# A change to a kernel

A Trainium2 kernel in raw Bass. Each change is traced through the code before it is run; then its result is given, and at the end why.

## The kernel

This version passes the check below. Parts that the changes do not touch are left out, as marked.

~~~python
from contextlib import ExitStack
import concourse.bass as bass
from concourse import mybir
F32 = mybir.dt.float32
F32R = mybir.dt.float32r
I32 = mybir.dt.int32
I16 = mybir.dt.int16
ALU = mybir.AluOpType
ACT = mybir.ActivationFunctionType
AX_X = mybir.AxisListType.X
P = 128
EPS = 1e-5
class Pos:
    def __init__(self, k, i=None, step=0):
        self.k, self.i, self.step = k, i, step
    def __add__(self, n):
        return Pos(self.k + n, self.i, self.step)
    def times(self, a, b=0):
        c = a * self.k + b
        return c if self.i is None else self.i * (a * self.step) + c
    def div(self, n):
        assert self.step % n == 0
        return Pos(self.k // n, self.i, self.step // n)
    def mod(self, n):
        assert self.step % n == 0
        return self.k % n
def wait(eng, sem, value):
    if not isinstance(value, int) or value > 0:
        eng.wait_ge(sem, value)
def gnn_moe_kernel(nc, x, src, dst, etype, basis, att, gate_w, root, bias,
                   moe_gate_wT, moe_gate_b, w1T, sb1, rb1, w2T, sb2, rb2, out):
    N, H = x.shape
# ... lines 33 to 39 left out
    NT = N // P + 1
    TAIL = N - P
    NG = NT // 2
    assert N % P and NT == 2 * NG + 1 and NT % 8 == 7
    PW = 2 * P
    NPAIR = (E + R * (PW - 1)) // PW
    ET = 2 * NPAIR
    assert NPAIR % 2 == 1
    ER, EC = 125, E // 125
    ISUB = 120 // NB
    BP = NB * ISUB
# ... lines 51 to 63 stand in the diff
    src_rows = nc.dram_tensor("src_rows", (ET, P), I16, kind="Internal").ap()
    w_dram = [nc.dram_tensor(f"w_dram{l}", (R * ISUB, P, H), F32, kind="Internal").ap() for l in range(2)]
    ctx = ExitStack()
    with ctx:
        base = nc.sbuf_base + (-nc.sbuf_base) % 64
        top = [base]
        def place(name, shape, dt=F32, at=None):
# ... lines 71 to 73 left out
            if at is None:
# ... lines 75 to 80 left out
        ones_lower = sb("ones_lower", [P, PW])
        ones, lower = ones_lower[:, 0:P], ones_lower[:, P:PW]
        before = sb("before", [P, P])
        gatew = [sb(f"gatew{l}", [P, R, H]) for l in range(2)]
        bias_b = [sb(f"bias_b{l}", [P, H]) for l in range(2)]
# ... lines 86 to 89 left out
        dst_slot = sb("dst_slot", [P, ET], I32)
        src_slot = sb("src_slot", [P, ET])
        src_row16 = sb("src_row16", [ET, P], I16)
        scat_slot = sb("scat_slot", [P, ET], I32)
        dups = sb("dups", [P, ET])
        trash_f = sb("trash_f", [P, ET])
        keep = sb("keep", [P, ET])
# ... lines 97 to 120 left out
        fill_rec = sb("fill_rec", [P, ET, 2], I32)
        zeros = sb("zeros", [P, H])
# ... lines 123 to 142 left out
        assert a6 <= a4 and e3 <= a3 <= e4
        late = max(e4, a4)
        top[0] = late
# ... lines 146 to 149 left out
        row_src = sb("row_src", [P, ET * P], I16)
        stage0, s1 = place("stage0", [P, KC, H], at=m_at)
        assert s1 <= top[0]
        xy_at = top[0]
        xin = sb("xin", [P, 4, 2, H])
        yout = sb("yout", [P, 2, 2, H])
        stage_w1, s3 = place("stage_w1", [P, KC, FH], at=xy_at)
        stage_w2, s4 = place("stage_w2", [P, FC, H], at=s3)
        assert s4 <= top[0]
# ... lines 159 to 162 left out
        xn_e = sb("xn_e", [P, 4, H])
        eh, el = sb("eh", [P, 2, H], F32R), sb("el", [P, 2, H], F32R)
        same = sb("same", [P, 2, 2, PW], F32R)
        msg = sb("msg", [P, 4, H])
        stage1, s2 = place("stage1", [P, KC, H], at=xe_at)
        assert s2 <= top[0]
        scratch = sb("scratch", [P, H])
        assert top[0] <= nc.sbuf_usable_end, (top[0], nc.sbuf_usable_end)
        th, tl = (th_a, th_b), (tl_a, tl_b)
        top[0] = late
        xr = sb("xr", [P, 2, QT, H])
        assert top[0] <= root2_end
# ... lines 175 to 194 left out
        pr = sb("pr", [P, QT, NE])
# ... lines 196 to 201 left out
        assert top[0] <= nc.sbuf_usable_end, (top[0], nc.sbuf_usable_end)
        bank = [ctx.enter_context(nc.psum_tensor(f"bank{i}", [P, 512], F32)) for i in range(8)]
        tpb, outb, wb, cnt = bank[0:2], bank[2:4], bank[4:6], bank[6]
        downb = [*wb, *tpb]
        def sem(name):
            return ctx.enter_context(nc.semaphore(name))
# ... lines 208 to 213 left out
        s_zero_rows = sem("trash_rows_zeroed")
# ... lines 215 to 231 left out
        s_norm = sem("tile_normalised")
        s_tp = sem("transposed")
        s_hi = sem("hi_written")
        s_lo = sem("lo_written")
        s_mm = sem("product_done")
# ... lines 237 to 242 stand in the diff
        s_gate = sem("gate_logit")
        s_sig = sem("gate_value")
        s_eh = sem("gated_hi")
        s_el = sem("gated_lo")
        s_scat = [sem(f"scattered{j}") for j in range(2)]
# ... lines 248 to 256 left out
        s_rs = sem("pair_rstd")
# ... lines 258 to 293 left out
        s_dn = sem("down_done")
        s_oe = sem("out_written")
        s_ost = [sem(f"out_stored{i}") for i in range(4)]
        def wait_apart(eng, sem, value):
            wait(eng, sem, value)
# ... lines 299 to 312 stand in the diff
                self.layer = LAYER[phase]
                self.T = t + START[phase]
                self.n = t + NODES_BEFORE[phase]
                self.g = t.div(2)
                self.gg = t.div(2) + (NG + 1) * self.layer
        class Pair:
            def __init__(self, phase, u):
                self.phase, self.u = phase, u
                self.layer = LAYER[phase]
                self.T = START[phase] + 2 * u
                self.U = PAIRS_BEFORE[phase] + u
                self.e = 2 * self.U
                self.two = 2 * (self.U % 2)
                self.own = 1 - u % 2
        def scattered(eng, layer):
            for j in range(2):
                eng.wait_ge(s_scat[j], 16 * NPAIR * (layer + 1))
        def pair_at(phase, u):
            return Pair(phase, u) if 0 <= u < NPAIR else None
        def later(st, ahead):
            if st.t.i is not None:
                return Step(st.phase, st.t + ahead)
# ... lines 335 to 342 stand in the diff
            for t in range(8):
                step(Step(phase, Pos(t)))
# ... lines 345 to 352 stand in the diff
            return st.t.div(2) + CS * st.layer
        def pair_rows(table, g, tiles):
            if tiles == 1:
                return table[TAIL:N, :].rearrange("(p j) d -> p j d", j=1)
            pairs = table[0:2 * P * NG, :].rearrange("(g p j) d -> g p j d", p=P, j=2)
# ... lines 358 to 363 stand in the diff
            for q in range(4):
                group(Pos(q))
            with eng.Fori(1, NQ // 4 - 1) as i:
                for k in range(4):
                    group(Pos(k, i, 4))
            for q in range(NQ - 4, NQ):
                group(Pos(q))
        def tiles_of(q):
            return QLAST if q.i is None and q.k == NQ - 1 else QT
        def missing(q):
            return q.i is None and q.k >= NQ
        block = ctx.enter_context(nc.Block())
        @block.sync
        def _(sp):
            def load_pair(phase, g):
                gg = g + (NG + 1) * LAYER[phase]
                tiles = 1 if g.i is None and g.k == NG else 2
                table = x if phase == SA else y1
                sp.dma_start(xin[:, gg.mod(4), 0:tiles, :], pair_rows(table, g, tiles)).then_inc(s_xin[gg.mod(4)], 16)
            def load_basis(layer, c):
                rows = basis[layer].rearrange("b (s i) o -> (b s) i o", s=ISUB)
                sl = slice(4 * c.k, 4 * c.k + 4) if c.i is None else bass.ds(c.times(4), 4)
                cg = c + CS * layer
                for q in (slice(0, BMAIN), slice(BMAIN, BP)):
                    sp.dma_start(basis_t[q, cg.mod(2), :, :], rows[q, sl, :]).then_inc(s_bin[cg.mod(2)], 16)
            def store_w(layer, u):
                ug = u + CS // 2 * layer
                wait(sp, s_wv, ug.times(2, 2))
                rows = w_dram[layer].rearrange("m (u c j) o -> u j m c o", c=2, j=4)
                for j in range(4):
                    if u.i is None:
                        dst_rows = rows[u.k, j]
                    else:
                        dst_rows = rows[bass.ds(u.times(1), 1), j].rearrange("u m c o -> m (u c) o")
                    sp.dma_start(dst_rows, wevac[32 * j:32 * j + R * ISUB, ug.mod(2), :, :]).then_inc(s_wst[ug.mod(2)], 16)
# ... lines 399 to 411 stand in the diff
                        else:
                            wait(sp, s_tp, st.T.times(1, 2))
                        load_pair(st.phase, st.g + 4)
                    if (st.t.i is not None or st.t.k > 1):
                        store_pair(st.phase, st.g + (-1))
                if c is not None:
                    if st.t.i is not None or st.t.k < 2 * CS - 4:
                        wait(sp, s_w, c.times(1, 1))
                        load_basis(st.layer, st.t.div(2) + 2)
                    if st.t.mod(4) == 3:
                        store_w(st.layer, st.t.div(4))
                if st.t.i is None and st.t.k in (2 * CS - 3, 2 * CS + 1):
                    first, last = (0, EARLY) if st.t.k < 2 * CS else (EARLY, CS)
                    for i in range(2):
                        sp.wait_ge(s_wst[i], 64 * (CS // 4 * st.layer + last // 4))
                    if st.layer:
                        sp.wait_ge(s_mm, C0)
                    rows = slice(4 * first, 4 * last)
                    sp.dma_start(wrl[rows, :, :].bitcast(F32),
                                 w_dram[st.layer].rearrange("m i o -> i m o")[rows]).then_inc(s_wl, 16)
            def store_pair(phase, g):
                gg = g + (NG + 1) * LAYER[phase]
                tiles = 1 if g.i is None and g.k == NG else 2
                n = g.times(2, tiles + NODES_BEFORE[phase])
# ... lines 436 to 451 stand in the diff
                sp.dma_start(t[:], a.rearrange("(p c) -> p c", p=ER)).then_inc(s_edges, 16)
            load_pair(SA, Pos(0))
            sp.dma_start(stage0[:], root[0].rearrange("(k p) o -> p k o", p=P)).then_inc(s_root[0], 16)
            for l in range(2):
                sp.dma_start(bias_b[l][:], bias[l].rearrange("(a d) -> a d", a=1).to_broadcast([P, H])).then_inc(s_small, 16)
                for s in range(R):
                    sp.dma_start(gatew[l][:, s, :], gate_w[l][s].rearrange("d a -> a d").to_broadcast([P, H])).then_inc(s_small, 16)
            for g in range(1, 4):
                load_pair(SA, Pos(g))
            for c in range(2):
                load_basis(0, Pos(c))
# ... lines 463 to 471 stand in the diff
            for c in range(1, FC):
                sp.dma_start(b1[:, c:c + 1], rb1[2 * c - 2:2 * c, :].rearrange("e (f a) -> (e f) a", a=1)).then_inc(s_sm2, 16)
            for i in range(3):
                sp.dma_start(b2[i * NR2:i * NR2 + NE, :], rb2).then_inc(s_sm2, 16)
                sp.dma_start(b2[i * NR2 + NE:(i + 1) * NR2, :], sb2).then_inc(s_sm2, 16)
            walk(sp, SA, step)
            flush_stores(SA)
            for c in range(2):
                load_basis(1, Pos(c))
            walk(sp, SC, step)
            flush_stores(SC)
            load_experts()
            def q_rows(table, q):
                if q.i is None and q.k == NQ - 1:
                    return table[N - QLAST * P:N, :].rearrange("(p j) d -> p j d", j=QLAST)
                groups = table[0:QT * P * (NQ - 1), :].rearrange("(q p j) d -> q p j d", p=P, j=QT)
                if q.i is None:
                    return groups[q.k]
                return groups[bass.ds(q.times(1), 1)].rearrange("q p j d -> p (q j) d")
            def q_tiles(q):
                return QLAST if q.i is None and q.k == NQ - 1 else QT
            def load_group(q):
                if q.i is None and q.k >= NQ:
# ... lines 495 to 497 left out
            def load_z(q):
                n = q_tiles(q)
                wait(sp, s_ost[q.mod(4)], q.div(4).times(16))
# ... lines 501 to 517 left out
            def group(q):
                if q.i is not None or q.k > 0:
# ... lines 520 to 526 left out
        def _(pool):
            pool.memset(ident[:], 0.0).then_inc(s_pool, 1)
            pool.memset(ones[:], 1.0).then_inc(s_pool, 1)
            pool.memset(zeros[:], 0.0).then_inc(s_pool, 1)
# ... lines 531 to 570 left out
            def rstd_of(r, m, mean, var, key, index, done):
                n = r.shape[-1]
                pool.tensor_scalar(r, var, EPS, None, ALU.add).then_inc(key, 1)
# ... lines 574 to 579 left out
            def pair_rstd(g):
                s, n = g.mod(4), 1 if g.i is None and g.k == NG else 2
                wait_apart(pool, s_ag, g.times(2, n))
                rstd_of(rstd[:, s, 0:n], nmr[:, s, 0:n], mv[:, s, 0:n, 0], mv[:, s, 0:n, 1], s_rs,
                        g, s_stat)
            for g in range(4):
                pair_rstd(Pos(g))
# ... lines 587 to 589 left out
            for g in range(4, pairs_done):
                pair_rstd(Pos(g))
# ... lines 592 to 595 left out
            pair_rstd(Pos(pairs_done))
# ... lines 597 to 599 left out
            pair_rstd(Pos(pairs_done + 1))
# ... lines 601 to 603 left out
            turn_g = TURN_AT // 2 + 3
            for g in range(pairs_done + 2, turn_g):
                pair_rstd(Pos(g))
            pool.wait_ge(s_row16, 1)
            pool.dma_start(src_rows, src_row16[:]).then_inc(s_srow, 16)
            pair_rstd(Pos(turn_g))
# ... lines 610 to 612 left out
            pool.dma_start(row_src[:],
                           src_rows.rearrange("(a t) p -> a (t p)", a=1).to_broadcast([P, ET * P])).then_inc(s_srcb, 16)
            def gather(pr):
                for e, t in ((pr.e, 2 * pr.u), (pr.e + 1, 2 * pr.u + 1)):
                    wait(pool, s_xn, e - 5)
                    pool.indirect_dma_start(out=gx[:, e % 6, :], out_offset=None, in_=x if pr.phase == SB else y1,
                                            in_offset=bass.IndirectOffsetOnAxis(ap=dst_slot[:, t:t + 1], axis=0))\
                        .then_inc(s_gx[e % 6], 16)
            def scatter(pr):
# ... lines 622 to 630 stand in the diff
                    pool.wait_ge(s_msg, e + 1)
                    pool.indirect_dma_start(out=y1 if pr.phase == SB else z,
                                            out_offset=bass.IndirectOffsetOnAxis(ap=scat_slot[:, t:t + 1], axis=0),
                                            in_=msg[:, e % 4, :], in_offset=None, compute_op=ALU.add)\
                        .then_inc(s_scat[e % 2], 16)
# ... lines 636 to 639 left out
            def ahead(phase, u):
                a4, a5 = pair_at(phase, u + 4), pair_at(phase, u + 5)
                if a5 and a5.u > 2:
                    gather(a5)
                if phase == SB and a4:
                    edge_root(a4)
            def edges(phase):
                for u in range(NPAIR):
                    if u:
# ... lines 649 to 664 stand in the diff
                ahead(SD, u)
            edges(SD)
            scattered(pool, 1)
            def group(q):
                if not missing(q + 3):
# ... lines 670 to 677 left out
            def add_x(q):
                n = tiles_of(q)
                wait(pool, s_zin[q.mod(4)], q.div(4).times(16, 16))
                wait(pool, s_xr[q.mod(2)], q.div(2).times(16, 16))
                zq = zr[:, q.mod(4), 0:n, :]
                pool.tensor_tensor(zq, zq, xr[:, q.mod(2), 0:n, :], ALU.add).then_inc(s_zx, 1)
# ... lines 684 to 688 left out
            walk_groups(pool, group)
        @block.scalar
        def _(act):
            act.wait_ge(s_root[0], 16)
            act.activation(root1h[:], stage0[:], ACT.Copy).then_inc(s_rooth, 1)
# ... lines 694 to 700 stand in the diff
                wait(act, s_tp, st.T.times(1, 1))
                wait(act, s_mm, st.T.times(1, -1))
                s = st.T.mod(2)
                f = ACT.Relu if st.phase == SC else ACT.Copy
                act.activation(th_a[:, s, :], tpb[s][:], f).then_inc(s_hi, 1)
            def edge_hi(pr):
                for b in range(2):
                    wait(act, s_tp, pr.T + b + 1)
                    wait(act, s_mm, pr.T - 2)
                    act.activation(th[pr.own][:, b, :], tpb[(pr.T + b) % 2][:], ACT.Copy).then_inc(s_hi, 1)
            def edge_xn(pr):
                for e in (pr.e, pr.e + 1):
                    s = e % 4
                    wait(act, s_el, e - 3)
                    if pr.phase == SB:
                        wait(act, s_est, pr.U + 1)
                        act.activation(xn_e[:, s, :], gx[:, e % 6, :], ACT.Identity, bias=enmr[:, s, :],
# ... lines 718 to 723 stand in the diff
                wait(act, s_gate, pr.e + 2)
                act.activation(gate[:, s:s + 2], logit[:, s:s + 2], ACT.Sigmoid).then_inc(s_sig, 1)
                wait(act, s_sig, pr.U + 1)
                if pr.u:
                    wait(act, s_tp, pr.T)
                for j in range(2):
                    act.activation(eh[:, j, :], xn_e[:, s + j, :], ACT.Copy, scale=gate[:, s + j:s + j + 1]).then_inc(s_eh, 1)
            def message(pr, j):
                e = pr.e + j
                wait(act, s_mm, pr.T + j + 1)
                wait(act, s_scat[j], 16 * (pr.U - 1))
                act.activation(msg[:, e % 4, :], outb[(pr.T + j) % 2][:], ACT.Copy).then_inc(s_msg, 1)
            def w_evac(c):
                u = c.div(2)
                wait(act, s_w, c.times(1, 1))
                if c.mod(2) == 0:
                    wait(act, s_wst[u.mod(2)], u.div(2).times(64))
                act.activation(wevac[:, u.mod(2), c.mod(2), :], wb[c.mod(2)][:], ACT.Copy).then_inc(s_wv, 1)
            def w_hi(layer, m):
                act.wait_ge(s_wl, 32 * (layer + 1))
# ... lines 744 to 752 left out
            def pair_step(phase, u):
                a1, a2, a3 = (pair_at(phase, u + n) for n in (1, 2, 3))
                if u > 0:
                    message(Pair(phase, u - 1), 1)
# ... lines 757 to 762 left out
                if u >= 0:
                    message(Pair(phase, u), 0)
                if phase == SD and u >= NPAIR - 5:
                    n = 2 * (u - (NPAIR - 5))
                    expert_hi(n)
                    expert_hi(n + 1)
            def step(st):
                a1, a2 = later(st, 1), later(st, 2)
                lead = lead_in(st)
                if a1:
# ... lines 773 to 778 stand in the diff
                if st.t.i is None:
                    if st.phase == SA and st.t.k == 1:
                        act.wait_ge(s_root[1], 16)
                        act.activation(root2h[:], stage1[:], ACT.Copy).then_inc(s_rooth, 1)
                    if W_SPLIT_AT <= st.t.k < W_SPLIT_AT + R * ISUB // 2:
                        for m in range(2):
                            w_hi(st.layer, 2 * (st.t.k - W_SPLIT_AT) + m)
                if lead:
                    pair_step(*lead)
            norm(Step(SA, Pos(0)))
            norm(Step(SA, Pos(1)))
            hi(Step(SA, Pos(0)))
# ... lines 791 to 797 stand in the diff
                pair_step(SD, u)
            message(Pair(SD, NPAIR - 1), 1)
            scattered(act, 1)
            def q_norm(q):
                n = tiles_of(q)
# ... lines 803 to 814 left out
            def gelu(q, c):
# ... lines 816 to 819 left out
                act.activation(gel[:, u % 2, 0:n], outb[u % 2][:, 0:n], ACT.Gelu,
# ... lines 821 to 869 left out
        def _(pe):
            def product(out_ap, hi_t, lo_t, hi_m, lo_m, ks, start=True, stop=True):
                ks = list(ks)
                for k in ks:
                    for a, b in ((hi_t, hi_m), (lo_t, hi_m), (hi_t, lo_m)):
                        first = start and k == ks[0] and a is hi_t and b is hi_m
                        last = stop and k == ks[-1] and b is lo_m
                        ins = pe.matmul(out_ap, a(k), b(k), start=first, stop=last)
                return ins
            pe.wait_ge(s_const, 1)
            pe.wait_ge(s_cnt, 1)
            pe.matmul(cnt[0:ER, 0:1], before[0:ER, 0:ER], e_scan[:, EC - 1:EC], start=True, stop=True)
            pe.matmul(cnt[:, 1:2], ones[0:ER, :], e_scan[:, EC - 1:EC], start=True, stop=True).then_inc(s_cnt, 1)
# ... lines 883 to 889 stand in the diff
                    if st.t.mod(2) == 0:
                        wait(pe, s_xin[st.gg.mod(4)], st.gg.div(4).times(16, 16))
                    source = xin[:, st.gg.mod(4), st.t.mod(2), :]
                for k in range(KC):
                    ins = pe.transpose(tpb[s][:, k * P:(k + 1) * P], source[:, k * P:(k + 1) * P], ident[:])
                ins.then_inc(s_tp, 1)
            def edge_turn(pr):
                wait(pe, s_same, 2 * pr.U + 2)
                wait(pe, s_el, pr.e + 2)
                for b in range(2):
                    wait(pe, s_lo, pr.T + b - 1)
                    for k in (2 * b, 2 * b + 1):
                        o = tpb[(pr.T + b) % 2][:, (k % 2) * PW:(k % 2 + 1) * PW]
                        for j in range(2):
                            m = same[:, pr.U % 2, j, :]
                            pe.matmul(o, eh[:, j, k * P:(k + 1) * P], m, start=j == 0, stop=False)
                            ins = pe.matmul(o, el[:, j, k * P:(k + 1) * P], m, start=False, stop=j == 1)
                    ins.then_inc(s_tp, 1)
# ... lines 908 to 915 stand in the diff
                product(outb[s][:], lambda k: th_a[:, s, k * P:(k + 1) * P], lambda k: tl_a[:, s, k * P:(k + 1) * P],
                        lambda k: rh[:, k, :], lambda k: rl[:, k, :], range(KC)).then_inc(s_mm, 1)
            def edge_multiply(pr):
                wait(pe, s_lo, pr.T + 2)
                r = pe.value_load(rel[0:1, pr.u:pr.u + 1], min_val=0, max_val=R - 1)
                def w(t):
                    return lambda k: t[:, bass.ds(r * ISUB + k, 1), :].rearrange("p m o -> p (m o)")
                for j in range(2):
# ... lines 924 to 930 stand in the diff
            def w_rows(c, layer):
                wait(pe, s_bin[c.mod(2)], c.div(2).times(32, 32))
                wait(pe, s_wv, c.times(1, -1))
                for j in range(4):
                    ins = pe.matmul(wb[c.mod(2)][32 * j:32 * j + 32, :], att_block[layer][:], basis_t[:, c.mod(2), j, :],
                                    start=True, stop=True, tile_position=(0, 32 * j))
                ins.then_inc(s_w, 1)
            def step(st):
                a1 = later(st, 1)
                lead = lead_in(st)
                if st.phase == SA and st.t.i is None and st.t.k == TURN_AT:
                    pe.wait_ge(s_slots, 2)
                    pe.transpose(bank[7][0:ET, 0:P], src_slot[:], ident[:]).then_inc(s_turned, 1)
                if a1:
                    transpose(a1)
                if lead and lead[1] == -1:
                    edge_turn(Pair(lead[0], 0))
                if st.t.i is None and st.t.k == 0:
                    pe.wait_ge(s_rootl, st.layer + 1)
                multiply(st)
                c = w_step(st)
                if c is not None:
                    w_rows(c, st.layer)
            def pair_step(phase, u):
                a1 = pair_at(phase, u + 1)
                if a1:
                    edge_turn(a1)
                if u == 0:
                    pe.wait_ge(s_wlo, R * ISUB * (LAYER[phase] + 1))
                edge_multiply(Pair(phase, u))
            transpose(Step(SA, Pos(0)))
# ... lines 962 to 967 stand in the diff
                pair_step(SD, u)
            scattered(pe, 1)
            pe.wait_ge(s_ewl, 2 * FC)
            pe.wait_ge(s_qs, 1)
            def q_transpose(q, k):
# ... lines 973 to 981 left out
            def up(q, c):
# ... lines 983 to 988 left out
                product(outb[u % 2][:, 0:n], lambda k: w1h[:, k, c * P:(c + 1) * P], lambda k: w1l[:, k, c * P:(c + 1) * P],
# ... lines 990 to 1027 left out
            def group(q):
                nxt = q + 1
                for c in range(FC):
                    if q.i is not None or q.k or c > 1:
# ... lines 1032 to 1053 left out
        def _(dve):
# ... lines 1055 to 1062 left out
            dve.tensor_tensor_scan(e_scan[:], ones[0:ER, 0:EC], e_zero[:], 0.0, ALU.mult, ALU.add).then_inc(s_cnt, 1)
# ... lines 1064 to 1069 left out
            link(dve.tensor_scalar(n_col[:, 1:2], n_col[:, 0:1], PW - 1, None, ALU.add))
# ... lines 1071 to 1073 left out
            link(dve.tensor_scalar(n_colf[:, 3:4], n_colf[:, 2:3], float(PW), None, ALU.mult))
            link(dve.tensor_tensor(e_f[:, 0, :], e_scan[:], e_zero[:], ALU.subtract))
            link(dve.tensor_scalar(e_f[:, 0, :], e_f[:, 0, :], n_colf[0:ER, 0:1], None, ALU.add))
            link(dve.tensor_tensor(e_f[:, 1, :], e_iota[:], e_f[:, 0, :], ALU.subtract))
            link(dve.tensor_scalar(e_f[:, 1, :], e_f[:, 1, :], n_colf[0:ER, 3:4], None, ALU.add))
            link(dve.tensor_tensor(e_f[:, 2, :], e_f[:, 0, :], e_f[:, 1, :], ALU.subtract))
            link(dve.tensor_tensor(e_f[:, 2, :], e_f[:, 2, :], e_zero[:], ALU.mult))
            link(dve.tensor_tensor(e_i[:, 0, :], e_f[:, 2, :], e_f[:, 1, :], ALU.add))
            dve.tensor_scalar(e_i[:, 1, :], e_i[:, 0, :], P - 1, None, ALU.bitwise_and)
            link(dve.tensor_scalar(e_i[:, 2, :], e_i[:, 0, :], 7, None, ALU.logical_shift_right))
            dve.scalar_tensor_tensor(out=e_pos[:], in0=e_i[:, 1, :], scalar=float(ET), in1=e_i[:, 2, :],
                                     op0=ALU.mult, op1=ALU.add).then_inc(s_pos, 1)
            dve.wait_ge(s_recl, 16 * 2 * R)
            link(dve.tensor_reduce(sub_mask[:], ident[0:BP, 0:BP].rearrange("p (b s) -> p s b", s=ISUB), AX_X, ALU.add))
# ... lines 1088 to 1093 left out
            def pair_stats(st):
                par, j = st.gg.mod(4), st.t.mod(2)
                n = 1 if is_tail(st) else 2
                if j == 0:
                    wait(dve, s_xin[par], st.gg.div(4).times(16, 16))
                dve.bn_stats(bn[:, par, j, :], xin[:, par, j, :]).then_inc(s_bn, 1)
                if j == n - 1:
                    wait_apart(dve, s_bn, st.n.times(1, 1))
                    for i in range(n):
                        dve.bn_aggr(mv[:, par, i, :], bn[:, par, i, :]).then_inc(s_ag, 1)
            def lo(st):
                wait(dve, s_hi, st.T.times(1, 1))
                s = st.T.mod(2)
                if st.phase == SC:
                    ins = dve.scalar_tensor_tensor(out=tl_a[:, s, :], in0=tpb[s][:], scalar=0.0, in1=th_a[:, s, :].bitcast(F32),
                                                   op0=ALU.max, op1=ALU.subtract)
                else:
                    ins = dve.tensor_tensor(tl_a[:, s, :], tpb[s][:], th_a[:, s, :].bitcast(F32), ALU.subtract)
                ins.then_inc(s_lo, 1)
            def edge_turned_lo(pr):
                for b in range(2):
                    wait(dve, s_hi, pr.T + b + 1)
                    dve.tensor_tensor(tl[pr.own][:, b, :], tpb[(pr.T + b) % 2][:], th[pr.own][:, b, :].bitcast(F32),
                                      ALU.subtract).then_inc(s_lo, 1)
# ... lines 1118 to 1128 stand in the diff
                    wait(dve, s_gx[e % 6], 16 * (e // 6 + 1))
                    wait(dve, s_xn, e - 3)
                    dve.bn_stats(ebn[:, s, :], gx[:, e % 6, :]).then_inc(s_ebn, 1)
                for e in (pr.e, pr.e + 1):
                    dve.wait_ge(s_ebn, e + 1)
# ... lines 1134 to 1136 left out
                dve.tensor_scalar(erstd[:, s, 0], emv[:, s, 1], EPS, None, ALU.add).then_inc(s_ers, 1)
# ... lines 1138 to 1142 left out
            def edge_gate(pr):
                r = dve.value_load(rel[0:1, pr.u:pr.u + 1], min_val=0, max_val=R - 1)
                for e in (pr.e, pr.e + 1):
# ... lines 1146 to 1148 left out
                    dve.scalar_tensor_tensor(out=scratch[:], in0=xn_e[:, s, :], scalar=1.0,
                                             in1=gatew[pr.layer][:, bass.ds(r, 1), :].rearrange("p r d -> p (r d)"),
                                             op0=ALU.mult, op1=ALU.mult, accum_out=logit[:, s:s + 1]).then_inc(s_gate, 1)
            def edge_lo(pr):
                for j in range(2):
                    s = pr.two + j
                    dve.wait_ge(s_eh, pr.e + j + 1)
                    dve.scalar_tensor_tensor(out=el[:, j, :], in0=xn_e[:, s, :], scalar=gate[:, s:s + 1],
                                             in1=eh[:, j, :].bitcast(F32), op0=ALU.mult, op1=ALU.subtract).then_inc(s_el, 1)
            def edge_same(pr):
                if pr.U > 1:
                    dve.wait_ge(s_tp, pr.T - 2 if pr.u > 1 else (pr.u + 1) * 2 + B0 + ET - 4)
                rows = row_src[:, pr.u * PW:(pr.u + 1) * PW]
# ... lines 1162 to 1165 left out
            def w_lo(layer, m):
                dve.wait_ge(s_wh, R * ISUB * layer + m + 1)
# ... lines 1168 to 1178 left out
            def find_repeats(first, count):
                for t in range(first, first + count):
                    first_row, masked = (t // 2 * PW, ones_lower[:, 0:PW]) if t % 2 else (t * P, lower[:])
# ... lines 1182 to 1186 left out
            def scatter_rows():
                dve.wait_ge(s_dup, ET)
# ... lines 1189 to 1191 left out
                dve.tensor_tensor(scat_slot[:], dups[:], trash_f[:], ALU.add).then_inc(s_sidx, 1)
            def pair_step(phase, u):
                a1, a2, a3, a4 = (pair_at(phase, u + n) for n in (1, 2, 3, 4))
                if a2:
                    edge_same(a2)
                if a3 and phase == SB:
                    edge_shift(a3)
# ... lines 1199 to 1205 stand in the diff
                    edge_gate(a3)
                if a4 and phase == SB:
                    edge_stats(a4)
                if phase == SD and u >= NPAIR - 5:
                    expert_lo(u - (NPAIR - 5))
            def step(st):
                a1, a4, b1_ = (later(st, n) for n in (1, 4, -1))
                lead = lead_in(st)
                if a1:
                    lo(a1)
                if b1_:
# ... lines 1217 to 1222 stand in the diff
                        dve.tensor_tensor(root2l[:], stage1[:], root2h[:].bitcast(F32), ALU.subtract).then_inc(s_rootl, 1)
                    if st.phase == SA and st.t.k == TURN_AT + 1:
                        dve.wait_ge(s_turned, 1)
                        dve.tensor_copy(src_row16[:], bank[7][0:ET, 0:P]).then_inc(s_row16, 1)
                    if st.phase == SA and st.t.k == REPEATS_AT:
                        dve.wait_ge(s_srcb, 16)
                    if st.phase == SA and REPEATS_AT <= st.t.k < REPEATS_AT + ET // 3:
                        find_repeats(3 * (st.t.k - REPEATS_AT), 3)
                    if st.phase == SA and st.t.k == REPEATS_AT + ET // 3:
                        scatter_rows()
                    if W_SPLIT_AT <= st.t.k < W_SPLIT_AT + R * ISUB // 2:
                        for m in range(2):
                            w_lo(st.layer, 2 * (st.t.k - W_SPLIT_AT) + m)
                if lead:
                    pair_step(*lead)
            for t in range(2):
                pair_stats(Step(SA, Pos(t)))
            dve.wait_ge(s_rooth, 1)
            dve.tensor_tensor(root1l[:], stage0[:], root1h[:].bitcast(F32), ALU.subtract).then_inc(s_rootl, 1)
            for t in range(2, 4):
                pair_stats(Step(SA, Pos(t)))
            lo(Step(SA, Pos(0)))
# ... lines 1245 to 1250 stand in the diff
                pair_step(SD, u)
            dve.wait_ge(s_mm, D0 + ET)
            for n in range(FC, 2 * FC):
                expert_lo(n)
            dve.wait_ge(s_sm2, 16 * (2 + FC + 6))
# ... lines 1256 to 1258 left out
            dve.scalar_tensor_tensor(out=b2r[:], in0=b2lo[:], scalar=lo_row[:, 0:1], in1=b2r[:].bitcast(F32),
                                     op0=ALU.mult, op1=ALU.add).then_inc(s_chain, 1)
# ... lines 1261 to 1264 left out
            for k in range(KC):
                dve.tensor_copy(gwp[:, k, :], zeros[:, 0:P])
            for i in range(2):
                ins = dve.tensor_copy(cwt[:, i, :], zeros[:])
# ... lines 1269 to 1309 left out
            def route_a(q, chain):
# ... lines 1311 to 1313 left out
                chain(dve.tensor_reduce(lgs[:, 0:n, :], parts, AX_X, ALU.add))
                chain(dve.tensor_tensor(lg[:, 0:n, :], lgs[:, 0:n, :],
                                        gbias[:].rearrange("p (a e) -> p a e", a=1).to_broadcast([P, n, NE]), ALU.add))
# ... lines 1317 to 1321 left out
            def route_b(q, chain):
                n = tiles_of(q)
                wait(dve, s_ex, q.times(1, 1))
                chain(dve.tensor_reduce(sm[:, 0:n], ex[:, 0:n, :], AX_X, ALU.add))
# ... lines 1326 to 1342 left out
            def q_out(q, j):
                wait(dve, s_dn, q.times(QT, j + 1))
                zt = zr[:, q.mod(4), j, :]
                dve.tensor_tensor(zt, downb[j][:], zt, ALU.add).then_inc(s_oe, 1)
# ... lines 1347 to 1369 left out
            for j in range(QT):
                ins = dve.tensor_tensor(zr[:, 0, j, :], zr[:, 0, j, :], xr[:, 0, j, :], ALU.add)
# ... lines 1372 to 1380 left out
def kernel(**inputs):
# ... lines 1382 to 1391 left out
    laid["gate_wT"] = f["ffn_gate_w"].T
    laid["w1T"] = _np.concatenate([f["ffn_sw1"].reshape(-1, d), f["ffn_rw1"].reshape(-1, d)]).T
# ... lines 1394 to 1408 left out
~~~

## The check

Each version is built for the chip and then run in the instruction-level simulator with its race detector on. The run must end, and the outputs must be finite and agree with the reference within bounds. A version can fail by a data race, a semaphore race, a deadlock, NaN or inf, wrong values, a read of memory that it has not written, or a refusal by the build. The simulator fills memory that was never written with NaN and refuses most reads of bytes that still belong to an earlier tile.

## Change 1, to the kernel above

~~~diff
--- before.py
+++ after.py
@@ -51,13 +51,17 @@
     BMAIN = BP // 16 * 16
     CS = P // 4
     EARLY = 28
-    TURN_AT, REPEATS_AT, W_SPLIT_AT = 48, 56, 68
+    TURN_AT, REPEATS_AT, W_SPLIT_AT = 48, 55, 68
     TRASH = N
     NQ = N // (4 * P) + 1
     QT = 4
     QLAST = 3
-    A0, B0, C0, D0 = 0, NT, NT + ET, 2 * NT + ET
-    SA, SB, SC, SD = "A", "B", "C", "D"
+    LATE = 5
+    NA = NT - LATE
+    assert NA % 2 == 0 and LATE < 8
+    A0, B0, L0, C0, D0 = 0, NA, NA + ET, NT + ET, 2 * NT + ET
+    SA, SB, SL, SC, SD = "A", "B", "late A", "C", "D"
+    NSTORE = [16 * ((NA // 2 + 1) // 2), 16 * (NA // 4)]
     y1 = nc.dram_tensor("y1", (N + PW, H), F32, kind="Internal").ap()
     z = nc.dram_tensor("z", (N + PW, H), F32, kind="Internal").ap()
     records = nc.dram_tensor("records", (P * ET, 2), I32, kind="Internal").ap()
@@ -237,6 +241,7 @@
         s_y = sem("y_written")
         s_msg = sem("message_written")
         s_ystore = [sem(f"y_stored{i}") for i in range(2)]
+        s_late = sem("late_rows_added")
         s_gx = [sem(f"gathered{i}") for i in range(6)]
         s_est = sem("edge_stats_known")
         s_xn = sem("edge_rows_normalised")
@@ -299,14 +304,19 @@
             if not isinstance(value, int):
                 eng.sem_inc(s_apart[0 if eng.engine == mybir.EngineType.DVE else 1], 1)
         def phase_of(S):
-            for name, first, count in ((SA, A0, NT), (SC, C0, NT)):
-                if first <= S < first + count:
-                    return name, S - first
+            for name, t0, t1 in ((SA, 0, NA), (SL, NA, NT), (SC, 0, NT)):
+                if START[name] + t0 <= S < START[name] + t1:
+                    return name, S - START[name]
             return None, 0
-        START = {SA: A0, SB: B0, SC: C0, SD: D0}
-        NODES_BEFORE = {SA: 0, SC: NT}
+        START = {SA: A0, SB: B0, SL: L0 - NA, SC: C0, SD: D0}
+        NODES_BEFORE = {SA: 0, SL: 0, SC: NT}
         PAIRS_BEFORE = {SB: 0, SD: NPAIR}
-        LAYER = {SA: 0, SB: 0, SC: 1, SD: 1}
+        LAYER = {SA: 0, SB: 0, SL: 0, SC: 1, SD: 1}
+        LAST = {SA: NA - 1, SC: NT - 1}
+        def stored(i, layer):
+            return NSTORE[i] + 16 * (NG + 1) // 2 * layer
+        def buffer_free(i, gg):
+            return gg.div(2).times(16, NSTORE[i] - 16 * (NG + 1) // 2 if gg.k > NG else 0)
         class Step:
             def __init__(self, phase, t):
                 self.phase, self.t = phase, t
@@ -335,8 +345,9 @@
             name, k = phase_of(st.T.k + ahead)
             return Step(name, Pos(k)) if name == st.phase else None
         def lead_in(st):
-            if st.t.i is None and st.t.k >= NT - 9 and (NT - 1 - st.t.k) % 2 == 0:
-                return (SB if st.phase == SA else SD), -1 - (NT - 1 - st.t.k) // 2
+            left = LAST[st.phase] - st.t.k if st.t.i is None and st.phase in LAST else -1
+            if 0 <= left < 9 and left % 2 == 0:
+                return (SB if st.phase == SA else SD), -1 - left // 2
             return None
         def walk(eng, phase, step):
             stop = 2 * CS - 16
@@ -345,8 +356,11 @@
             with eng.Fori(1, stop // 8) as i:
                 for k in range(8):
                     step(Step(phase, Pos(k, i, 8)))
-            for t in range(stop, NT):
+            for t in range(stop, LAST[phase] + 1):
                 step(Step(phase, Pos(t)))
+        zero_rows = [(y1, r) for r in range(NA * P, N + PW, P)] + [(z, r) for r in range(N, N + PW, P)]
+        zero_stores = len(zero_rows)
+        LATE_DMAS = (LATE + 1) // 2
         def w_step(st):
             if st.t.mod(2) == 0 or (st.t.i is None and st.t.k >= 2 * CS):
                 return None
@@ -358,6 +372,7 @@
             if g.i is None:
                 return pairs[g.k]
             return pairs[bass.ds(g.times(1), 1)].rearrange("g p j d -> p (g j) d")
+        late_steps = [Step(SL, Pos(t)) for t in range(NA, NT)]
         def is_tail(st):
             return st.t.i is None and st.t.k == NT - 1
         def walk_groups(eng, group):
@@ -399,13 +414,15 @@
             def step(st):
                 if st.phase == SC and st.t.i is None and st.t.k == 0:
                     scattered(sp, 0)
-                    sp.wait_ge(s_norm, NT)
                     for g in range(4):
+                        sp.wait_ge(s_norm, min(NT, 2 * (NG - 3 + g) + 2))
                         load_pair(SC, Pos(g))
                 j = st.t.mod(2)
                 c = w_step(st)
                 if j == 0:
                     more = st.t.i is not None or st.g.k + 4 <= NG
+                    if st.phase == SC and st.t.i is None and st.g.k + 4 == NA // 2:
+                        sp.wait_ge(s_late, 16 * LATE_DMAS)
                     if more:
                         if st.phase == SA:
                             wait(sp, s_norm, st.n.times(1, 2))
@@ -436,16 +453,15 @@
                 wait(sp, s_y, n)
                 if tiles == 1:
                     before_gg = gg + (-1)
-                    sp.wait_ge(s_ystore[before_gg.mod(2)], 16 * (before_gg.k // 2 + 1))
+                    sp.wait_ge(s_ystore[before_gg.mod(2)], buffer_free(before_gg.mod(2), before_gg) + 16)
                 table = y1 if phase == SA else z
                 sp.dma_start(pair_rows(table, g, tiles), yout[:, gg.mod(2), 0:tiles, :]).then_inc(s_ystore[gg.mod(2)], 16)
             def flush_stores(phase):
-                for g in range(NG, NG + 1):
-                    store_pair(phase, Pos(g))
+                store_pair(phase, Pos(LAST[phase] // 2))
             def load_experts():
                 sp.wait_ge(s_mm, D0)
-                sp.wait_ge(s_ystore[0], 16 * (NG + 1))
-                sp.wait_ge(s_ystore[1], 16 * (NG + 1))
+                for i in range(2):
+                    sp.wait_ge(s_ystore[i], stored(i, 1))
                 sp.dma_start(stage_w1[:], w1T.rearrange("(k p) f -> p k f", p=P)).then_inc(s_stw, 16)
                 sp.dma_start(stage_w2[:], w2T.rearrange("(c p) d -> p c d", p=P)).then_inc(s_stw, 16)
             for t, a in ((e_type, etype), (e_src, src), (e_dst, dst)):
@@ -463,9 +479,9 @@
             sp.dma_start(stage1[:], root[1].rearrange("(k p) o -> p k o", p=P)).then_inc(s_root[1], 16)
             sp.wait_ge(s_const, 1)
             sp.dma_start(records.rearrange("(p t) c -> p t c", p=P), fill_rec[:]).then_inc(s_fill, 16)
-            for table in (y1, z):
-                for i in range(2):
-                    sp.dma_start(table[N + i * P:N + (i + 1) * P, :], zeros[:]).then_inc(s_zero_rows, 16)
+            for table, r in zero_rows:
+                n = min(P, N + PW - r)
+                sp.dma_start(table[r:r + n, :], zeros[0:n, :]).then_inc(s_zero_rows, 16)
             sp.dma_start(gw[:], moe_gate_wT.rearrange("(k p) e -> p k e", p=P)).then_inc(s_sm2, 16)
             sp.dma_start(gbias[:], moe_gate_b.rearrange("(a e) -> a e", a=1).to_broadcast([P, NE])).then_inc(s_sm2, 16)
             sp.dma_start(b1[:, 0:1], sb1.rearrange("n (f a) -> (n f) a", a=1)).then_inc(s_sm2, 16)
@@ -622,9 +638,9 @@
                 if pr.u == 0:
                     if pr.phase == SB:
                         pool.wait_ge(s_sidx, 1)
-                        pool.wait_ge(s_zero_rows, 64)
+                        pool.wait_ge(s_zero_rows, 16 * zero_stores)
                     for i in range(2):
-                        pool.wait_ge(s_ystore[i], 16 * (NG + 1) // 2 * (pr.layer + 1))
+                        pool.wait_ge(s_ystore[i], stored(i, pr.layer))
                 for j in range(2):
                     wait(pool, s_scat[j], 16 * pr.U)
                 for e, t in ((pr.e, 2 * pr.u), (pr.e + 1, 2 * pr.u + 1)):
@@ -649,16 +665,25 @@
                         scatter(Pair(phase, u - 1))
                     ahead(phase, u)
                 scatter(Pair(phase, NPAIR - 1))
-            for g in range(turn_g + 1, NG - 1):
+            for g in range(turn_g + 1, NA // 2 - 1):
                 pair_rstd(Pos(g))
-            for u in range(3):
-                gather(Pair(SB, u))
-            for g in range(NG - 1, NG + 1):
-                pair_rstd(Pos(g))
+                if g == NA // 2 - 5:
+                    for u in range(3):
+                        gather(Pair(SB, u))
             for u in range(-4, 0):
                 ahead(SB, u)
+                if NA // 2 + u + 3 < NG:
+                    pair_rstd(Pos(NA // 2 + u + 3))
+            pair_rstd(Pos(NG))
             edges(SB)
             scattered(pool, 0)
+            for g in range(NA // 2, NG):
+                pool.wait_ge(s_y, 2 * g + 2)
+                pool.dma_start(pair_rows(y1, Pos(g), 2), yout[:, g % 2, :, :], accum_op=ALU.add).then_inc(s_late, 16)
+            pool.wait_ge(s_y, NT)
+            again = P - N % P
+            pool.dma_start(y1[TAIL + again:N, :], xn_e[again:P, 0, :], accum_op=ALU.add).then_inc(s_late, 16)
+            pool.wait_ge(s_late, 16 * LATE_DMAS)
             for u in range(3):
                 gather(Pair(SD, u))
             for u in range(-4, 0):
@@ -694,7 +719,10 @@
             def norm(st):
                 par, j = st.gg.mod(4), st.t.mod(2)
                 wait(act, s_stat, st.gg.times(1, 1))
-                wait(act, s_tp, st.T.times(1, -1))
+                if st.phase == SL and st.t.k < NA + 2:
+                    wait(act, s_tp, st.t.k - 1)
+                else:
+                    wait(act, s_tp, st.T.times(1, -1))
                 act.activation(xn_a[:, st.t.mod(2), :], xin[:, par, j, :], ACT.Identity,
                                bias=nmr[:, par, j:j + 1], scale=rstd[:, par, j:j + 1]).then_inc(s_norm, 1)
             def hi(st):
@@ -718,6 +746,8 @@
                                        scale=erstd[:, s, :]).then_inc(s_xn, 1)
                     else:
                         wait(act, s_gx[e % 6], 16 * (e // 6 + 1))
+                        if pr.u == 0:
+                            act.wait_ge(s_late, 16 * LATE_DMAS)
                         act.activation(xn_e[:, s, :], gx[:, e % 6, :], ACT.Relu).then_inc(s_xn, 1)
             def edge_gated(pr):
                 s = pr.two
@@ -773,6 +803,8 @@
                     hi(a1)
                 if a2 and st.phase == SA:
                     norm(a2)
+                elif st.phase == SA:
+                    norm(Step(SL, st.t + 2))
                 c = w_step(st)
                 if c is not None:
                     w_evac(c)
@@ -791,7 +823,13 @@
             walk(act, SA, step)
             for u in range(NPAIR):
                 pair_step(SB, u)
+            hi(late_steps[0])
             message(Pair(SB, NPAIR - 1), 1)
+            for st in late_steps:
+                if not is_tail(st):
+                    hi(Step(SL, st.t + 1))
+                if st.t.k + 2 < NT:
+                    norm(Step(SL, st.t + 2))
             hi(Step(SC, Pos(0)))
             walk(act, SC, step)
             for u in range(NPAIR):
@@ -883,7 +921,7 @@
             def transpose(st):
                 s = st.T.mod(2)
                 wait(pe, s_lo, st.T.times(1, -1))
-                if st.phase == SA:
+                if st.layer == 0:
                     wait(pe, s_norm, st.n.times(1, 1))
                     source = xn_a[:, st.t.mod(2), :]
                 else:
@@ -908,8 +946,8 @@
             def multiply(st):
                 s = st.T.mod(2)
                 wait(pe, s_lo, st.T.times(1, 1))
-                if st.phase == SC and st.t.i is None and st.t.k < 2:
-                    pe.wait_ge(s_msg, ET - 1 + st.t.k)
+                if st.phase == SL and st.t.k < NA + 2:
+                    pe.wait_ge(s_msg, ET - 1 + st.t.k - NA)
                 else:
                     wait(pe, s_y, st.n.times(1, -1))
                 rh, rl = (root1h, root1l) if st.layer == 0 else (root2h, root2l)
@@ -924,7 +962,7 @@
                     if pr.u:
                         pe.wait_ge(s_msg, pr.e + j - 1)
                     else:
-                        pe.wait_ge(s_y, NT * (pr.layer + 1) - 1 + j)
+                        pe.wait_ge(s_y, (NT + NT if pr.layer else NA) - 1 + j)
                     def turned(t):
                         return lambda k: t[pr.own][:, k // 2, (k % 2) * PW + j * P:(k % 2) * PW + (j + 1) * P]
                     product(outb[(pr.T + j) % 2][:], turned(th), turned(tl), w(wrh), w(wrl), range(KC)).then_inc(s_mm, 1)
@@ -962,6 +1000,11 @@
             walk(pe, SA, step)
             for u in range(NPAIR):
                 pair_step(SB, u)
+            transpose(late_steps[0])
+            for st in late_steps:
+                if not is_tail(st):
+                    transpose(Step(SL, st.t + 1))
+                multiply(st)
             transpose(Step(SC, Pos(0)))
             walk(pe, SC, step)
             for u in range(NPAIR):
@@ -1118,11 +1161,13 @@
             def y_out(st):
                 wait(dve, s_mm, st.T.times(1, 1))
                 if st.t.mod(2) == 0:
-                    wait(dve, s_ystore[st.gg.mod(2)], st.gg.div(2).times(16))
+                    wait(dve, s_ystore[st.gg.mod(2)], buffer_free(st.gg.mod(2), st.gg))
                 if st.t.i is None and st.t.k == 0 and st.phase == SA:
                     dve.wait_ge(s_small, 16 * 2 * (R + 1))
-                dve.tensor_tensor(yout[:, st.gg.mod(2), st.t.mod(2), :], outb[st.T.mod(2)][:], bias_b[st.layer][:],
-                                  ALU.add).then_inc(s_y, 1)
+                if st.t.i is None and st.t.k in (0, 2) and st.phase == SC:
+                    dve.wait_ge(s_late, 16 * LATE_DMAS)
+                target = xn_e[:, 0, :] if st.phase == SL and is_tail(st) else yout[:, st.gg.mod(2), st.t.mod(2), :]
+                dve.tensor_tensor(target, outb[st.T.mod(2)][:], bias_b[st.layer][:], ALU.add).then_inc(s_y, 1)
             def edge_stats(pr):
                 for e in (pr.e, pr.e + 1):
                     s = e % 4
@@ -1199,7 +1244,8 @@
                 if a1:
                     edge_turned_lo(a1)
                 if u == 0:
-                    y_out(Step(SA if phase == SB else SC, Pos(NT - 1)))
+                    nodes = SA if phase == SB else SC
+                    y_out(Step(nodes, Pos(LAST[nodes])))
                 if a2:
                     edge_lo(a2)
                 if a3:
@@ -1217,6 +1263,10 @@
                     y_out(b1_)
                 if a4 and st.phase == SA:
                     pair_stats(a4)
+                elif st.phase == SA:
+                    pair_stats(Step(SL, st.t + 4))
+                    if st.t.k + 1 == NA:
+                        pair_stats(late_steps[-1])
                 if st.t.i is None:
                     if st.phase == SA and st.t.k == 1:
                         dve.wait_ge(s_rooth, 2)
@@ -1245,6 +1295,11 @@
             walk(dve, SA, step)
             for u in range(NPAIR):
                 pair_step(SB, u)
+            lo(late_steps[0])
+            for st in late_steps:
+                if not is_tail(st):
+                    lo(Step(SL, st.t + 1))
+                y_out(st)
             lo(Step(SC, Pos(0)))
             walk(dve, SC, step)
             for u in range(NPAIR):
~~~

### Trace

1. The diff, hunk by hunk.
- Constants: `REPEATS_AT` 56→55; `LATE = 5`, `NA`, `L0`, phase `SL`, `NSTORE`.
- `s_late` is new; `phase_of`, `START`, `LAST`, `stored`, `buffer_free` and `lead_in` are recomputed.
- `walk` ends at `LAST[phase]`; `zero_rows`, `LATE_DMAS` and `late_steps` are new.
- SP: SC reload waits, the `s_late` wait, the tail wait, flush, experts and zero stores.
- Pool: `s_zero_rows` and `s_ystore` targets, order of `pair_rstd` and `gather`, three accumulating DMAs into `y1`.
- ACT, PE, DVE: late `norm`, `hi`, `transpose`, `multiply`, `lo` and `y_out` after SB; the tail result goes to `xn_e[:, 0, :]`.

2. Sizes. N is not printed. The asserts give NT % 8 = 7, and NT = 79 (N = 10000) is a working value: NG = 39, NA = 74. DVE must reach `REPEATS_AT + ET // 3` by step 73, so ET//3 ≤ 18; ET = 54 fits exactly, and 56 would have missed, which explains the move. `W_SPLIT_AT + R*ISUB//2` must be ≤ 74, so R*ISUB ≤ 12. H = 512 gives ISUB = 4, hence R ≤ 3. R is not shown, so this stays open.

3. Numbering. With ET = 54, A has T 0..73, B 74..127, SL has START 54 and T 128..132, and C0 = 133. The increments of `s_tp`, `s_hi`, `s_lo` and `s_mm` follow T in that order on each engine. `later` at t = 73 calls `phase_of(74)`, which returns None, so nothing crosses phases. `edge_same` uses B0+ET−4, which moves with B0.

4. Does the SA tail still prepare late tiles? DVE runs `pair_stats(Step(SL, st.t + 4))` at k = 70..73 for tiles 74..77, plus tile 78 at 73, so `s_ag` reaches 79. SP loads pairs 37, 38, 39 at k = 66, 68, 70. ACT runs `norm` of 74 and 75 at k = 72, 73, needing `s_stat` 38.

5. Could Pool's new order form a cycle? `pair_rstd(35)` needs stats from k = 67. `ahead(-4)` follows, then rstd 36 (k = 69), `ahead(-3)`, rstd 37 (k = 71), `ahead(-2)`, rstd 38 (k = 73), `ahead(-1)`, rstd 39. In each DVE step `pair_stats` precedes `pair_step`. `gather(3)` needs `s_xn` 2, and `gather(4)` needs 4, from ACT k = 69 and 71. ACT's k = 72 wait needs only rstd 37, which precedes those gathers. No cycle.

6. Late norms. Tile 74 reuses `xn_a` slot 0, last transposed as tile 72: `wait(act, s_tp, st.t.k - 1)` = 73. Tile 75 waits 74. Tile 76 waits T−1 = 129, which is the transpose of tile 74. All are exact.

7. `outb` reuse. Pair 0 waits `s_y` 73 and 74, matching A tiles 72 and 73. SL tiles 74 and 75 wait `s_msg` 53 and 54. Tile 76 waits `s_y` 75. SC tile 0 waits 78, which is tile 77 (T−2). ACT issues `hi(late_steps[0])` before the last message; that `hi` needs `s_mm` 127 and transpose 74, neither depending on the message. PE transposes 75 using the norm already made, multiplies 74 at `s_msg` 53, and `s_msg` 54 then arrives. The chain advances. DVE `lo(76)` before `y_out(75)` needs product 74 only.

8. Store counts. Layer 0 stores pairs 0..36: 19 even, 18 odd, so NSTORE = [304, 288]. `buffer_free` for pair 37 is 288, for 38 is 304, for gg 40 is 320−16 = 304, for gg 41 is 320−32 = 288. The SC tail waits for gg 78: 608+16 = 624 = 39 stores. `flush_stores(SA)` stores pair 36 at `s_y` 74, which DVE supplies in SB pair step 0.

9. `y1` rows. Pair 37 starts at row 9472 = NA·P. The zero list covers 9472..10255 in seven stores, with z two: 9 × 16 = 144, and Pool waits `16 * zero_stores`. Accumulates cover 9472..9727, 9728..9983, and 9984..9999 from partitions 112..127. The tail tile starts at 9872, and 9872+112 = 9984, so nothing is added twice. They follow `scattered(pool, 0)`, so no accumulate overlaps a scatter; the Trainium skill's DMA page warns that overlapping accumulates lose additions. Issuing them from Pool matches its rule that accumulation is SWDGE only.

10. Readers of those rows. SD gathers follow `pool.wait_ge(s_late, 48)`. SP waits on the same value before loading pair 37 at k = 66, then 38 and 39. SC loads of pairs 0..3 touch only early rows. Three DMAs share `s_late`, but every wait is for the full 48.

11. Does `xn_e` slot 0 clash? Its last edge is e = 52, read by ACT in `edge_gated` and by DVE. DVE has waited for `s_eh` ≥ 53 in `edge_lo` before `y_out`. The next write is e = 56 in SD pair 1, after ACT's `s_late` wait at pair 0. `yout` is rewritten in SC only after DVE waits for `s_late`.

12. `xin` reuse. SC loads wait `s_norm` 74, 76, 78, 79 for slots last holding pairs 36, 37, 38, 39. Each matches its last reader.

13. Earlier gathers at g = 32. Pool has already waited on `s_row16`, behind PE's `s_slots` wait. `gx` is also live all through SC, beside the basis buffers, so an overlay with those is excluded. Layout lines for `xn_a`, `gx` and root1 are left out.

14. Lead-in now overlaps `find_repeats` more (steps 65..73 against 55..72). Its output buffer is in left-out lines. If it were `same`, step 71's `edge_same` could be damaged. Nothing printed decides this.

15. Weighing. All printed counters, slots and row ranges balance. The riskiest new access is the accumulate into `y1`, closed by `scattered(pool, 0)` before it and the `s_late` waits after it. What remains is hidden: R*ISUB, the scratch target, and buffer overlays across SB. The forecast is a pass.

Verdict before the run: it passes the check (chance of passing: 77 in 100).

### Result

The version deadlocked.

~~~text
DeadlockException: Deadlock detected!
simulate(): machine quiescent with 9 timeline(s) still parked — deadlock:
  Core 0: DVE waits for SP, SP waits for PE, PE waits for DVE.
  The program has branches, so an instruction said to be still to come may never run.
  Core 0: DVE is stuck at I-14863 (TensorTensor, kernel.py:1170): y_stored1 (Sem137) is 288 and must be >= 304. SP I-558 (DMACopy, kernel.py:458) would add 16, but comes 11 instructions after I-541, where SP is stuck; 11 more instructions would add to it.
  Core 0: SP is stuck at I-541 (DMACopy, kernel.py:403): w_rows_formed (Sem155) is 32 and must be >= 33. PE I-7924 (Matmult, kernel.py:973) would add 1, but comes 35 instructions after I-7886, where PE is stuck; 15 more instructions would add to it.
  Core 0: PE is stuck at I-7886 (EventSemaphore, just before kernel.py:915): lo_written (Sem132) is 121 and must be >= 122. DVE I-14865 (TensorScalarPtr, kernel.py:1151) would add 1, but comes 1 instruction after I-14863, where DVE is stuck; 88 more instructions would add to it.
  Core 0: ACT is stuck at I-3352 (EventSemaphore, just before kernel.py:733): transposed (Sem130) is 123 and must be >= 124. PE I-7904 (Matmult, kernel.py:932) would add 1, but comes 17 instructions after I-7886, where PE is stuck; 86 more instructions would add to it.
  Core 0: PL is stuck at I-1893
~~~

## Trying a fix

DVE is parked in `y_out`: `y_stored1` is 288, and 304 is wanted. `lo_written` is 121 and the next `lo` follows at once, so this is the last late tile, just before SC's `lo`. That tile has `gg` = 39, buffer 1, so `buffer_free` asks 16 * 19 = 304. But `NSTORE[1]` is 288: SP stops at pair 36, and the next store on buffer 1 belongs to SC. SP awaits `w_rows_formed` 33 from PE, which awaits `lo_written` 122 from DVE. Pool's line is cut. Trace step 8 checked 37, 38, 40 and 41, not 39. The change moved the tail's `target` to `xn_e` but kept the `yout` wait. The repair must drop that wait for the late tail only; altering `buffer_free` would touch correct counts, such as 288 and 304 for pairs 37 and 38.

~~~diff
--- before.py
+++ after.py
@@ -1161,5 +1161,5 @@
             def y_out(st):
                 wait(dve, s_mm, st.T.times(1, 1))
-                if st.t.mod(2) == 0:
+                if st.t.mod(2) == 0 and not (st.phase == SL and is_tail(st)):
                     wait(dve, s_ystore[st.gg.mod(2)], buffer_free(st.gg.mod(2), st.gg))
                 if st.t.i is None and st.t.k == 0 and st.phase == SA:
~~~

The late tail writes no `yout`, so it needs no store count. Its `s_mm` wait and the earlier `s_eh` waits put it behind the readers of `xn_e` slot 0. `s_y` then reaches 79, Pool raises `s_late` to 48, and SC's counts balance: the SC tail asks 592 on buffer 1, which is 18 plus 19 stores. The remaining risk is a second fault in SC or SD, or an overlay in left-out lines, that the deadlock hid. A pass is likely. Chance of passing: 83 in 100.

The patched version passed the check.

The pass confirms that the late tail needs no store count, and no second fault showed; the patched version was not run on a chip. The patch cures the fault: it drops a wait that could not be met and guarded a `yout` slot that this tile does not write. No overlap and no part of the change is given up. The counts for pairs 37 and 38 are untouched, and no other printed line needs mending. The try was wrong that the repair must drop the wait and that altering `buffer_free` would touch correct counts: limiting its layer-0 result to `NSTORE[i]` would give 288 for pair 39 and leave 288 and 304 for pairs 37 and 38.

## Why change 1 failed

A wait for at least a count clears only if the increments that can come before it reach that count. That is what such a wait means; the counts come from the code's arithmetic, and the runs bear them out. Before the change, odd pairs 1 to 37 made 19 stores on buffer 1, exactly what the tail asked for, and the tail wrote `yout`, so it needed that wait. A chip would hang too (not run): the Trainium skill's page on debugging hangs lists unsatisfiable semaphore waits as a cause.

The trace in hindsight. Step 8 is the failure. It had already found `NSTORE` = [304, 288], yet it passed over the one index at which `buffer_free` and the stores disagree. Step 11 followed the tail's new target `xn_e` without asking whether the `yout` wait still applied to it; the patched version exempts that tile. N was not needed: with NT = 8m+7, the wait is 16(2m+1) and the stores give 16·2m.

ET = 54 in steps 2 and 3 was a guess and wrong. The need for `lo_written` 122 puts C0 at 121, and with NT = 79 that gives ET = 42. So B has T 74 to 115, SL has START 42 and T 116 to 120, the `s_msg` targets in step 7 are 41 and 42, and the slot-0 edges in step 11 are e = 40 and then 44. The 129 of step 6 becomes 117, the `s_mm` 127 of step 7 becomes 115, and the `s_eh` 53 of step 11 becomes 41.

`ET // 3` is 14, so repeats run in steps 55 to 68, and the claimed reason for `REPEATS_AT` fails, since 56 would also fit. Step 14's range 55..72 is false for the same reason: `find_repeats` ends at step 68 and `scatter_rows` runs at 69, so the `edge_same` of step 71 comes after both and its worry falls away. Step 15's "All printed counters, slots and row ranges balance" was false, and so was its claim that what remains is hidden: the fault lay in printed lines.

To carry over. When some stores move to another queue and semaphore, evaluate every remaining wait on the old semaphore at each moved index, the tail included, against the increments that can come before that wait clears. Where a result moves to another buffer, check whether its wait for the old buffer is still needed and can still be met.
